# A change to a kernel

A Trainium2 kernel in raw Bass. Each change is traced through the code before it is run; then its result is given, and at the end why.

## The inputs

From the reference program:

~~~python
kernel_name = 'mk_prb_d1_jaxref_r8_3587d5'
~~~

The reference program's inputs, by name, type and shape:

~~~text
L0_attn_x: float32 [8, 1024, 128]
L0_attn_Wq: float32 [6, 128, 128]
L0_attn_bq: float32 [6, 128]
L0_attn_Wk: float32 [6, 128, 128]
L0_attn_bk: float32 [6, 128]
L0_attn_Wv: float32 [6, 128, 128]
L0_attn_bv: float32 [6, 128]
L0_attn_Wo: float32 [6, 128, 128]
L0_attn_bo: float32 [6, 128]
L0_attn_omega: float32 [6, 8, 8]
L0_attn_g1: float32 [6, 128]
L0_attn_be1: float32 [6, 128]
L0_attn_W1: float32 [6, 128, 512]
L0_attn_bf1: float32 [6, 512]
L0_attn_W2: float32 [6, 512, 128]
L0_attn_bf2: float32 [6, 128]
L0_attn_g2: float32 [6, 128]
L0_attn_be2: float32 [6, 128]
L0_ffn_weight_q: int8 [128, 128]
L0_ffn_weight_scale: float32 [128]
L0_ffn_bias: float32 [128]
~~~

## The kernel

This version passes the check below. Parts that the changes do not touch are left out, as marked.

~~~python
import concourse.bass as bass
from concourse import mybir
from contextlib import ExitStack
F32 = mybir.dt.float32
BF16 = mybir.dt.bfloat16
I8 = mybir.dt.int8
I32 = mybir.dt.int32
ALU = mybir.AluOpType
ACT = mybir.ActivationFunctionType
AX_X = mybir.AxisListType.X
P = 128
L = 6
H = 16
D = 8
M = 8
FE = 2 * M
NG = 2
CH = 4
T = CH * P
HC = P // 2
NH = 2 * CH
NB = 16
U = L * NB
D1 = D + 1
FF = 512
FB = FF // P
LN_EPS = 1e-5
ATT_EPS = 1e-6
Q_EPS = 1e-6
HEAD_SCALE = D ** -0.25
SQ_SCALE = (0.5 * D ** -0.5) ** 0.5
ROUND = 12582912.0
# ... lines 33 to 42 left out
V_BQ, V_BK, V_G1, V_BE1, V_G2, V_BE2, V_BF1 = 0, 1, 2, 3, 4, 5, 6
V_OM = V_BF1 + FB
NV = V_OM + M
R_BV, R_G1, R_BE1, R_BF2, R_G2, R_BE2, R_BON = range(7)
NR = 7
W_Q, W_K, W_V, W_O, W_1, W_2 = 0, P, 2 * P, 3 * P, 4 * P, 4 * P + FF
# ... lines 49 to 55 stand in the diff
    with ExitStack() as ctx:
        def sb(name, shape, dt=F32):
            return ctx.enter_context(nc.sbuf_tensor(name, shape, dt))
        def sem(name):
            return ctx.enter_context(nc.semaphore(name))
        cst = sb("cst", [P, C_ALL])
# ... lines 62 to 67 stand in the diff
        wi8 = sb("wi8", [P, P // 4], I32)
        wi = sb("wi", [P, P], BF16)
        x_tok = sb("x_tok", [P, NB, T])
        x_dim = sb("x_dim", [P, NB, T])
        xin = sb("xin", [P, 2, T])
        z0 = sb("z0", [P, T])
        qk = sb("qk", [P, 2, T])
        sq = sb("sq", [P, 2, T])
# ... lines 76 to 78 left out
        vbd = sb("vbd", [P, 2, CH, H, 2 * D1])
        pw = sb("pw", [P, 2, 4, T])
        cum = sb("cum", [P, 2, NH, 4 * D1])
        st = sb("st", [P, NH, NG, 8 * D1])
        rden = sb("rden", [P, 2, 2, 2 * H])
        a_tok = sb("a_tok", [P, 2, 2, P])
# ... lines 85 to 94 stand in the diff
        hs = sb("hs", [P, T])
        xs = sb("xs", [P, T])
# ... lines 97 to 113 stand in the diff
            attended den_ready rden_ready att_ready att_transposed adim_stored
# ... lines 115 to 122 stand in the diff
                self.eng = eng
            def wait(self, name, u, per, k):
                if u >= 0:
                    self.eng.wait_ge(s[name], per * u + k)
            def wait_state(self, u, k):
                if u >= 0:
                    self.eng.wait_ge(s["state_added"], (2 * NH - 1) * (u // 2) + NH * (u % 2) + k)
        def state_adds(u):
            return NH - u % 2
        class Step:
# ... lines 133 to 158 stand in the diff
            sp.dma_start(cst[:, :], const).then_inc(s["const_loaded"], 16)
# ... lines 160 to 165 stand in the diff
            load_x(0)
            load_x(1)
            def load_layer(l):
# ... lines 169 to 171 left out
                sp.dma_start(w[:, i, W_V:W_V + P], Wv[l, :, :]).then_inc(s["weights_loaded"], 16)
                sp.dma_start(r[:, i, :, :].rearrange("p a b -> p (a b)"), rows[l, :, :].to_broadcast([P, NR * P]))\
                    .then_inc(s["weights_loaded"], 16)
                sp.dma_start(w[:, i, W_O:W_O + P], Wo[l, :, :]).then_inc(s["weights_loaded"], 16)
# ... lines 176 to 215 stand in the diff
                    name, per, k = freed[before[0]]
                    ck.wait(name, before[1], per, k)
                return bank_of[what, u]
# ... lines 219 to 229 left out
            def logits(f, half):
# ... lines 231 to 252 left out
            def values_in(f):
                to = bank("v", f)
                for n in range(CH):
                    last = mm(to[:, n * P:(n + 1) * P], x_dim[:, f % NB, n * P:(n + 1) * P], weights(f, W_V),
                              start=True, stop=True)
                last.then_inc(s["v_projected"], 1)
            def transpose_keys(f, g):
                ck.wait("features_ready", f, 4, 2 * g + 2)
                to = bank(("kt0", "kt1")[g], f)
                for n in range(CH):
                    last = pe.transpose(to[:, n * P:(n + 1) * P], feat[:, f % 2, 1, g, n * P:(n + 1) * P], ident)
                last.then_inc(s["k_transposed"], 1)
# ... lines 265 to 319 left out
            def transpose_att(a):
                ck.wait("att_ready", a, 2, 2)
                to = bank("att", a)[:, :].rearrange("p (m n c i) -> p m n c i", m=2, n=2, c=2)
                for m in range(2):
                    for cp in range(2):
                        last = pe.transpose(to[:, m, :, cp, :], a_tok[:, m, cp, :], ident)
                last.then_inc(s["att_transposed"], 1)
            def project_out(b):
                ck.wait("adim_stored", b, 1, 1)
                to = bank("wo", b)
                for n in range(CH):
                    last = mm(to[:, n * P:(n + 1) * P], a_dim[:, n * P:(n + 1) * P], weights(b, W_O), start=True, stop=True)
                last.then_inc(s["o_projected"], 1)
            def transpose_z(what, u, z, ready, done):
                ck.wait(ready, u, 1, 1)
                to = bank(what, u)
                for n in range(CH):
                    last = pe.transpose(to[:, n * P:(n + 1) * P], z[:, n * P:(n + 1) * P], ident)
                last.then_inc(s[done], 1)
            def hidden(b, k):
                if k == 0:
                    ck.wait("h1_dim_ready", b, 1, 1)
                mm(bank(("h0", "h1", "h2", "h3")[k], b)[:, :], weights(b, W_1 + k * P), h1_dim[:, :], start=True, stop=True)\
                    .then_inc(s["hidden_ready"], 1)
            def feed_down(c, half):
# ... lines 345 to 347 left out
                to = bank_of["ff", c]
                for n in (2 * half, 2 * half + 1):
                    for k in range(FB):
                        last = mm(to[:, n * P:(n + 1) * P], relu[:, k, n * P:(n + 1) * P], weights(c, W_2 + k * P),
# ... lines 352 to 358 stand in the diff
                    project_out(g.b)
                if g.f is not None:
# ... lines 361 to 363 left out
                    scores(g.a, 1)
                    keys_values(g.a)
# ... lines 366 to 415 stand in the diff
                ck.wait("projected", f, 2, j + 1)
                ck.wait("logits_ready", f - 1, 4, 4)
                act.activation(qk[:, j, :], bank_of["qk"[j], f][:, :], ACT.Identity, bias=vec[:, l, V_BQ + j:V_BQ + j + 1])\
# ... lines 419 to 429 left out
            def mask_queries(f, g):
                ck.wait("features_ready", f, 4, 2 * g + 2)
                ck.wait("scores_ready", f - 1, 8, 8)
                for e in range(2):
                    act.activation(qm[:, g, e, :], feat[:, f % 2, 0, g, :], ACT.Copy, scale=cst[:, C_EVEN + e:C_EVEN + e + 1])\
                        .then_inc(s["q_masked"], 1)
            def store_keys(f, g):
# ... lines 437 to 463 stand in the diff
                    act.activation(x_dim[:, g.c % NB, :], bank_of["z2", g.c][:, :], ACT.Identity, bias=vec[:, l, V_BE2:V_BE2 + 1],
                                   scale=vec[:, l, V_G2:V_G2 + 1]).then_inc(s["xdim_stored"], 1)
                if g.pre is not None:
                    ck.wait("z0_transposed", g.pre, 1, 1)
                    act.activation(x_dim[:, g.pre, :], bank_of["x0", g.pre][:, :], ACT.Copy).then_inc(s["x0_dim"], 1)
                if g.a is not None:
# ... lines 470 to 489 stand in the diff
                                vec[:, l, V_OM:V_OM + M].unsqueeze(1).to_broadcast([P, 8, M]), ALU.mult).then_inc(s["om_ready"], 1)
            v.tensor_copy(wi[:, :], wi8[:, :].bitcast(I8)).then_inc(s["wi_ready"], 1)
            dve.wait_ge(s["vbd_set"], 1)
# ... lines 493 to 495 left out
            def norm_stats(src, i, wait_stats, s_stats, s_mv):
                for n in range(CH):
                    v.bn_stats(stats[:, i, n, :], src[:, n * P:(n + 1) * P]).then_inc(s[s_stats], 1)
                wait_stats()
                v.memset(spare[:, :], 0.0)
                for n in range(CH):
                    v.bn_aggr(mv[:, i, n, :], stats[:, i, n, :]).then_inc(s[s_mv], 1)
            def normalise(dst, src, i, signal):
                for n in range(CH):
                    last = v.tensor_scalar(dst[:, n * P:(n + 1) * P], src[:, n * P:(n + 1) * P], mv[:, i, n, 0:1],
                                           rstd[:, i, n:n + 1], ALU.subtract, ALU.mult)
                last.then_inc(s[signal], 1)
# ... lines 508 to 534 left out
            def divide(a, m):
                ck.wait("attended", a, 2, m + 1)
                acc = B[:, 0:2 * H * D1].rearrange("p (h k) -> p h k", k=D1)
                v.tensor_scalar(rden[:, m, 0, :], acc[:, :, D], ATT_EPS, None, ALU.add).then_inc(s["den_ready"], 1)
                ck.wait("den_ready", a, 2, m + 1)
                v.reciprocal(rden[:, m, 1, :], rden[:, m, 0, :]).then_inc(s["rden_ready"], 1)
                ck.wait("rden_ready", a, 2, m + 1)
# ... lines 542 to 659 stand in the diff
                return t.rearrange("p (n d) -> p n d", n=CH)
            def inv_std(i, signal_add, signal, wait_added):
                g_.tensor_tensor(vep[:, i, :], mv[:, i, :, 1], eps4, ALU.add).then_inc(s[signal_add], 1)
                wait_added()
                g_.tensor_tensor(rstd[:, i, :], vep[:, i, :], pow4, ALU.pow).then_inc(s[signal], 1)
            def normalise(dst, src, i, signal):
                for n in range(CH):
# ... lines 667 to 672 stand in the diff
                    pool.wait_ge(s["weights_loaded"], 16 * LOADS * (l + 1))
                    g_.tensor_tensor(r[:, l % 2, R_BE1, :], r[:, l % 2, R_BE1, :], r[:, l % 2, R_BF2, :], ALU.add)\
                        .then_inc(s["rows_summed"], 1)
# ... lines 676 to 697 stand in the diff
                    g_.tensor_tensor(by_chunk(hs[:, :]), by_chunk(z1[:, :]), r[:, l % 2, R_G1, :].unsqueeze(1).to_broadcast(chunks),
                                     ALU.mult).then_inc(s["h1_scaled"], 1)
                    ck.wait("h1_scaled", g.b, 1, 1)
# ... lines 701 to 745 stand in the diff
    c[:, C_ID:C_ID + P] = np.eye(P)
    c[:, C_CAUSAL:C_CAUSAL + HC] = (p[:, None] % HC <= p[None, :HC]) / FE
    head = np.arange(8 * D1) // D1
    c[:, C_STATE:C_STATE + 8 * D1] = (p[:, None] // FE == head[None, :]) / FE
# ... lines 750 to 759 left out
def kernel(**inputs):
# ... lines 761 to 763 left out
    given = {n[8:]: np.asarray(a) for n, a in inputs.items() if n.startswith("L0_attn_")}
    arrays = {f"in_{n}": np.ascontiguousarray(given[n]) for n in ["x", "Wq", "Wk", "Wv", "Wo", "W1", "W2"]}
# ... lines 766 to 769 left out
    arrays["in_vectors"] = np.ascontiguousarray(np.concatenate(
        [given["bq"][:, q_cols, None], given["bk"][:, k_cols, None]] + [given[n][:, :, None] for n in ["g1", "be1", "g2", "be2"]]
        + [given["bf1"].reshape(L, FB, P).transpose(0, 2, 1), np.tile(given["omega"], (1, H, 1))], axis=2))
    bo_next = np.concatenate([given["bo"][1:], np.zeros_like(given["bo"][:1])])
# ... lines 774 to 779 stand in the diff
    arrays["const_table"] = constants(np)
    nc = bacc.Bacc("TRN2", target_bir_lowering=False, num_devices=1)
    args = [nc.dram_tensor(n, a.shape, mybir.dt.from_np(a.dtype), kind="ExternalInput").ap() for n, a in arrays.items()]
    out = nc.dram_tensor("result", arrays["in_x"].shape, F32, kind="ExternalOutput").ap()
# ... lines 784 to 786 left out
~~~

## The check

Each version is built for the chip and then run in the instruction-level simulator with its race detector on. The run must end, and the outputs must be finite and agree with the reference within bounds. A version can fail by a data race, a semaphore race, a deadlock, NaN or inf, wrong values, a read of memory that it has not written, or a refusal by the build. The simulator fills memory that was never written with NaN and refuses most reads of bytes that still belong to an earlier tile.

## Change 1, to the kernel above

~~~diff
--- before.py
+++ after.py
@@ -49,7 +49,7 @@
 W_ALL = 4 * P + 2 * FF
 LOADS = 7
 Q_HEADS = (0, 8, 4, 12)
-def build(nc, x, Wq, Wk, Wv, Wo, W1, W2, vectors, rows, bo_first, wq_t, wscale, bias, const, out):
+def build(nc, x, Wq, Wk, Wv, Wo, W1, W2, vectors, rows, bo_first, be2_last, wq_t, wscale, bias, const, out):
     x_v = x.rearrange("b (k n p) d -> (b k) p n d", n=CH, p=P)
     out_v = out.rearrange("b (k n p) d -> (b k) p n d", n=CH, p=P)
     W2_v = W2.rearrange("l (f p) n -> l p f n", p=P)
@@ -62,6 +62,7 @@
         w = sb("w", [P, 2, W_ALL])
         r = sb("r", [P, 2, NR, P])
         bo0 = sb("bo0", [P, P])
+        q_rows = sb("q_rows", [P, 3, P])
         vec = sb("vec", [P, L, NV])
         b_sq = sb("b_sq", [P, L, 2])
         om = sb("om", [P, L, 64])
@@ -85,10 +86,10 @@
         a_dim = sb("a_dim", [P, T])
         t1 = sb("t1", [P, T])
         t2 = sb("t2", [P, T])
-        stats = sb("stats", [P, 3, CH, 6])
-        mv = sb("mv", [P, 3, CH, 2])
-        vep = sb("vep", [P, 3, CH])
-        rstd = sb("rstd", [P, 3, CH])
+        stats = sb("stats", [P, 4, CH, 6])
+        mv = sb("mv", [P, 4, CH, 2])
+        vep = sb("vep", [P, 4, CH])
+        rstd = sb("rstd", [P, 4, CH])
         spare = sb("spare", [P, 1])
         z1 = sb("z1", [P, T])
         z2 = sb("z2", [P, T])
@@ -97,17 +98,19 @@
         h1 = sb("h1", [P, 2, T])
         h1_dim = sb("h1_dim", [P, T])
         relu = sb("relu", [P, FB, T])
-        q_rows = r[:, 0, 0:2, :]
-        z, tb = z1, t2
-        qT = sq[:, 0, 0:T // 2].bitcast(BF16)
-        biased = h1_dim
-        amax = sb("amax", [P, 2, 3, CH])
-        x_last = pw[:, 0, :, :]
+        xe = sb("xe", [P, T])
+        ze = sb("ze", [P, T])
+        qe = sb("qe", [P, 2, T])
+        amax = sb("amax", [P, 3, CH])
+        qT = sb("qT", [P, T], BF16)
+        acc = qe[:, 1, :]
+        res = sb("res", [P, 2, T])
+        back = xin
         X = ctx.enter_context(nc.psum_tensor("X", [P, 4, 512], F32))
         B = ctx.enter_context(nc.psum_tensor("B", [P, 512], F32))
         G = [ctx.enter_context(nc.psum_tensor(f"G{i}", [P, 512], F32)) for i in range(3)]
         ident = cst[:, C_ID:C_ID + P]
-        names = """const_loaded rows_loaded weights_loaded rows_summed om_ready bsq_ready vbd_set cum_set
+        names = """const_loaded q_rows_summed weights_loaded rows_summed om_ready bsq_ready vbd_set cum_set
             x_loaded0 x_loaded1 stats0 mv0 vep0 rstd0 z0_ready z0_transposed x0_dim x0_tok
             projected operands_ready logits_half logits_ready features_ready q_masked v_projected v_stored
             k_transposed ktok_stored scores_ready pw_ready kv_ready state_added state_ready
@@ -115,8 +118,8 @@
             o_projected t1_ready stats1 mv1 vep1 rstd1 z1_ready z1_transposed h1_scaled h1_ready h1_dim_ready
             hidden_ready relu_ready ff_down t2_ready stats2 mv2 vep2 rstd2 z2_ready z2_transposed
             x_scaled x_stored xdim_stored
-            f_loaded0 f_loaded1 f_loaded2 f_loaded3 f_stats f_mv f_vep f_rstd f_z f_amax f_scale f_inv f_mul f_low f_q f_transposed
-            f_qT f_acc f_mm f_xsum f_bias f_out stored0 stored1 wi_ready""".split()
+            xe_loaded e_stats e_mv e_vep e_rstd ze_ready amax_ready e_scale e_inverse e_scaled e_rounded e_ready
+            e_transposed qT_ready e_product e_rescaled x_shifted e_summed e_stored0 e_stored1 back_loaded0 back_loaded1 out_stored wi_ready""".split()
         s = {n: sem(n) for n in names}
         class Clock:
             def __init__(self, eng):
@@ -133,26 +136,29 @@
             def __init__(self, i):
                 def unit(lag, end=U):
                     return i + lag if 0 <= i + lag < end else None
+                self.i = i
                 self.pre, self.f, self.a, self.b, self.c = unit(2, NB), unit(1), unit(0), unit(-1), unit(-2)
+                self.more = self.c is not None and self.c < U - NB
+            def quant(self, k):
+                e, off = divmod(self.i - 2 - k, 5)
+                return e if off == 0 and 0 <= e < NB else None
         steps = [Step(i) for i in range(-2, U + 2)]
         freed = {"wo": ("t1_ready", 1, 1), "q": ("operands_ready", 4, 2), "k": ("operands_ready", 4, 4),
                  "ff": ("t2_ready", 1, 1), "v": ("v_stored", 2, 2), "kt0": ("ktok_stored", 2, 1),
                  "kt1": ("ktok_stored", 2, 2), "z1": ("h1_dim_ready", 1, 1), "h0": ("relu_ready", 4, 1),
                  "h1": ("relu_ready", 4, 2), "h2": ("relu_ready", 4, 3), "h3": ("relu_ready", 4, 4),
-                 "z2": ("xdim_stored", 1, 1), "x0": ("x0_dim", 1, 1), "att": ("adim_stored", 1, 1)}
+                 "z2": ("xdim_stored", 1, 1), "x0": ("x0_dim", 1, 1), "att": ("adim_stored", 1, 1),
+                 "eT": ("qT_ready", 1, 1), "e": ("e_rescaled", 1, 1)}
         bank_of, tenant_before = {}, {}
         ring = []
         for g in steps:
-            for what, u in (("wo", g.b), ("q", g.f), ("k", g.f), ("ff", g.c), ("v", g.f), ("kt0", g.f), ("kt1", g.f),
-                            ("z1", g.b), ("h0", g.b), ("h1", g.b), ("h2", g.b), ("h3", g.b), ("z2", g.c),
-                            ("x0", g.pre), ("att", g.a)):
+            for what, u in (("wo", g.b), ("q", g.f), ("k", g.f), ("ff", g.c), ("v", g.f), ("eT", g.quant(4)), ("z1", g.b),
+                            ("kt0", g.f), ("kt1", g.f), ("h0", g.b), ("h1", g.b), ("h2", g.b), ("h3", g.b),
+                            ("e", g.quant(4)), ("z2", g.c if g.more else None), ("x0", g.pre), ("att", g.a)):
                 if u is not None:
                     bank_of[what, u] = G[len(ring) % 3]
                     tenant_before[what, u] = ring[-3] if len(ring) > 2 else None
                     ring.append((what, u))
-        def wait_before(eng, name, value):
-            if not (isinstance(value, int) and value == 0):
-                eng.wait_ge(s[name], value)
         block = ctx.enter_context(nc.Block())
         @block.sync
         def _(sp):
@@ -160,6 +166,10 @@
             sp.dma_start(vec[:, :, :], vectors.rearrange("l p v -> p l v")).then_inc(s["const_loaded"], 16)
             sp.dma_start(wi8[:, :], wq_t).then_inc(s["const_loaded"], 16)
             sp.dma_start(bo0[:, :], bo_first.to_broadcast([P, P])).then_inc(s["const_loaded"], 16)
+            sp.dma_start(q_rows[:, 0, :], wscale.unsqueeze(0).to_broadcast([P, P])).then_inc(s["const_loaded"], 16)
+            sp.dma_start(q_rows[:, 1, :], bias.unsqueeze(0).to_broadcast([P, P])).then_inc(s["const_loaded"], 16)
+            sp.dma_start(q_rows[:, 2, :], be2_last.to_broadcast([P, P])).then_inc(s["const_loaded"], 16)
+            ck = Clock(sp)
             def load_x(b):
                 sp.dma_start(xin[:, b % 2, :].rearrange("p (n d) -> p n d", n=CH), x_v[b, :, :, :])\
                     .then_inc(s[f"x_loaded{b % 2}"], 16)
@@ -176,40 +186,49 @@
                 sp.dma_start(w[:, i, W_1:W_1 + FF], W1[l, :, :]).then_inc(s["weights_loaded"], 16)
                 sp.dma_start(w[:, i, W_2:W_2 + FF].rearrange("p (f n) -> p f n", f=FB), W2_v[l, :, :, :])\
                     .then_inc(s["weights_loaded"], 16)
+            def blocks(t):
+                return t.rearrange("p (n d) -> p n d", n=CH)
             load_layer(0)
-            for b in range(2, NB):
-                sp.wait_ge(s["z0_ready"], b - 1)
-                load_x(b)
-            load_layer(1)
-            for l in range(2, L):
-                sp.wait_ge(s["ff_down"], (l - 1) * NB)
-                sp.wait_ge(s["x_stored"], (l - 1) * NB)
-                sp.wait_ge(s["weights_loaded"], 16 * LOADS * l)
-                load_layer(l)
-            sp.wait_ge(s["xdim_stored"], U)
-            sp.wait_ge(s["x_stored"], U)
-            sp.dma_start(q_rows[:, 0, :], wscale.unsqueeze(0).to_broadcast([P, P])).then_inc(s["rows_loaded"], 16)
-            sp.dma_start(q_rows[:, 1, :], bias.unsqueeze(0).to_broadcast([P, P])).then_inc(s["rows_loaded"], 16)
-            def f_load(b, p):
-                sp.dma_start(x_last[:, p, :].rearrange("p (n d) -> p n d", n=CH), x_v[b, :, :, :]).then_inc(s[f"f_loaded{p}"], 16)
-            def f_store(b, p):
-                sp.wait_ge(s["f_out"], b + 1)
-                sp.dma_start(out_v[b, :, :, :], relu[:, 2 * p, :].rearrange("p (n d) -> p n d", n=CH)).then_inc(s[f"stored{p}"], 16)
-            for b in range(4):
-                f_load(b, b)
-            with sp.Fori(0, NB // 4 - 1) as i:
-                for p in range(4):
-                    f_store(i * 4 + p, p % 2)
-                    f_load(i * 4 + 4 + p, p)
-            for b in range(NB - 4, NB):
-                f_store(b, b % 2)
-            for p in range(2):
-                sp.wait_ge(s[f"stored{p}"], 16 * (NB // 2))
+            for g in steps:
+                if g.pre is not None and g.pre + 1 < NB and g.pre >= 1:
+                    ck.wait("z0_ready", g.pre - 1, 1, 1)
+                    load_x(g.pre + 1)
+                if g.i == 0:
+                    load_layer(1)
+                if g.c is not None and g.c % NB == 0 and NB <= g.c < U - NB:
+                    l = g.c // NB
+                    ck.wait("ff_down", g.c - 1, 1, 1)
+                    ck.wait("x_stored", g.c - 1, 1, 1)
+                    sp.wait_ge(s["weights_loaded"], 16 * LOADS * (l + 1))
+                    load_layer(l + 1)
+                e = g.quant(0)
+                if e is not None:
+                    ck.wait("ze_ready", e - 1, 1, 1)
+                    ck.wait("x_shifted", e - 1, 1, 1)
+                    sp.dma_start(blocks(xe[:, :]), x_v[e, :, :, :]).then_inc(s["xe_loaded"], 16)
+                e = g.quant(5)
+                if e is not None:
+                    ck.wait("e_summed", e, 1, 1)
+                    sp.dma_start(out_v[e, :, :, :], blocks(res[:, e % 2, :])).then_inc(s[f"e_stored{e % 2}"], 16)
+                if g.b is not None and g.b >= U - NB:
+                    b = g.b - (U - NB)
+                    ck.wait(f"e_stored{b % 2}", b // 2, 16, 16)
+                    if b >= 2:
+                        ck.wait("x_stored", g.b - 2, 1, 1)
+                    sp.dma_start(blocks(back[:, b % 2, :]), out_v[b, :, :, :]).then_inc(s[f"back_loaded{b % 2}"], 16)
+                if g.c is not None and g.c >= U - NB:
+                    b = g.c - (U - NB)
+                    ck.wait("x_stored", g.c, 1, 1)
+                    ck.wait(f"back_loaded{b % 2}", b // 2, 16, 16)
+                    sp.dma_start(out_v[b, :, :, :], blocks(x_tok[:, b, :])).then_inc(s["out_stored"], 16)
+            sp.wait_ge(s["e_stored0"], 8 * NB)
+            sp.wait_ge(s["e_stored1"], 8 * NB)
+            sp.wait_ge(s["out_stored"], 16 * NB)
         @block.tensor
         def _(pe):
             ck = Clock(pe)
             mm = pe.matmul
-            pe.wait_ge(s["const_loaded"], 64)
+            pe.wait_ge(s["const_loaded"], 112)
             def bank(what, u):
                 before = tenant_before[what, u]
                 if before is not None:
@@ -352,7 +371,22 @@
                                   start=(k == 0), stop=(k == FB - 1))
                 if half == 1:
                     last.then_inc(s["ff_down"], 1)
+            def transpose_quantised(e):
+                ck.wait("e_ready", e, 1, 1)
+                to = bank("eT", e)
+                for n in range(CH):
+                    last = pe.transpose(to[:, n * P:(n + 1) * P], qe[:, 0, n * P:(n + 1) * P], ident)
+                last.then_inc(s["e_transposed"], 1)
+            def multiply_quantised(e):
+                ck.wait("qT_ready", e, 1, 1)
+                if e == 0:
+                    pe.wait_ge(s["wi_ready"], 1)
+                to = bank("e", e)
+                for n in range(CH):
+                    last = mm(to[:, n * P:(n + 1) * P], qT[:, n * P:(n + 1) * P], wi[:, :], start=True, stop=True)
+                last.then_inc(s["e_product"], 1)
             for g in steps:
+                e = g.quant(4)
                 if g.a is not None:
                     scores(g.a, 0)
                 if g.b is not None:
@@ -366,50 +400,40 @@
                 if g.c is not None:
                     feed_down(g.c, 0)
                 if g.f is not None:
+                    values_in(g.f)
                     logits(g.f, 0)
+                    logits(g.f, 1)
                 if g.c is not None:
                     feed_down(g.c, 1)
+                if e is not None:
+                    transpose_quantised(e)
+                if g.a is not None:
+                    attend(g.a, 0)
+                if g.b is not None:
+                    transpose_z("z1", g.b, z1, "z1_ready", "z1_transposed")
                 if g.f is not None:
-                    logits(g.f, 1)
-                if g.a is not None:
-                    attend(g.a, 0)
-                if g.f is not None:
-                    values_in(g.f)
                     transpose_keys(g.f, 0)
+                    transpose_keys(g.f, 1)
+                if g.b is not None:
+                    hidden(g.b, 0)
+                    hidden(g.b, 1)
                 if g.a is not None:
                     attend(g.a, 1)
-                if g.f is not None:
-                    transpose_keys(g.f, 1)
-                if g.b is not None:
-                    transpose_z("z1", g.b, z1, "z1_ready", "z1_transposed")
-                    for k in range(FB):
-                        hidden(g.b, k)
-                if g.c is not None:
+                if g.b is not None:
+                    hidden(g.b, 2)
+                    hidden(g.b, 3)
+                if e is not None:
+                    multiply_quantised(e)
+                if g.more:
                     transpose_z("z2", g.c, z2, "z2_ready", "z2_transposed")
                 if g.pre is not None:
                     transpose_z("x0", g.pre, z0, "z0_ready", "z0_transposed")
                 if g.a is not None:
                     transpose_att(g.a)
-            pe.wait_ge(s["xdim_stored"], U)
-            pe.wait_ge(s["wi_ready"], 1)
-            def last_pass(i):
-                pe.wait_ge(s["f_q"], i + 1)
-                wait_before(pe, "f_qT", i)
-                for n in range(CH):
-                    last = pe.transpose(G[0][:, n * P:(n + 1) * P], h1[:, 0, n * P:(n + 1) * P], ident)
-                last.then_inc(s["f_transposed"], 1)
-                pe.wait_ge(s["f_qT"], i + 1)
-                wait_before(pe, "f_acc", i * CH)
-                for n in range(CH):
-                    last = mm(G[1][:, n * P:(n + 1) * P], qT[:, n * P:(n + 1) * P], wi[:, :], start=True, stop=True)
-                last.then_inc(s["f_mm"], 1)
-            last_pass(0)
-            with pe.Fori(1, NB) as i:
-                last_pass(i)
         @block.scalar
         def _(act):
             ck = Clock(act)
-            act.wait_ge(s["const_loaded"], 64)
+            act.wait_ge(s["const_loaded"], 112)
             act.wait_ge(s["bsq_ready"], 1)
             def operands(f, j):
                 l = f // NB
@@ -437,27 +461,42 @@
                 ck.wait("k_transposed", f, 2, g + 1)
                 ck.wait("kv_ready", f - 1, 1, 1)
                 act.activation(ktok[:, g, :], bank_of[("kt0", "kt1")[g], f][:, :], ACT.Copy).then_inc(s["ktok_stored"], 1)
+            def hide(b, k):
+                ck.wait("hidden_ready", b, 4, k + 1)
+                act.activation(relu[:, k, :], bank_of[("h0", "h1", "h2", "h3")[k], b][:, :], ACT.Relu,
+                               bias=vec[:, b // NB, V_BF1 + k:V_BF1 + k + 1]).then_inc(s["relu_ready"], 1)
             for g in steps:
+                e = g.quant(4)
                 if g.f is not None:
                     operands(g.f, 0)
                     operands(g.f, 1)
                     for i in range(4):
                         features(g.f, i)
-                    for i in range(NG):
-                        mask_queries(g.f, i)
-                        store_keys(g.f, i)
+                if e is not None:
+                    ck.wait("e_transposed", e, 1, 1)
+                    ck.wait("e_product", e - 1, 1, 1)
+                    act.activation(qT[:, :], bank_of["eT", e][:, :], ACT.Copy).then_inc(s["qT_ready"], 1)
+                if g.f is not None:
+                    mask_queries(g.f, 0)
                 if g.b is not None:
                     l = g.b // NB
                     ck.wait("z1_transposed", g.b, 1, 1)
                     ck.wait("hidden_ready", g.b - 1, 4, 4)
                     act.activation(h1_dim[:, :], bank_of["z1", g.b][:, :], ACT.Identity, bias=vec[:, l, V_BE1:V_BE1 + 1],
                                    scale=vec[:, l, V_G1:V_G1 + 1]).then_inc(s["h1_dim_ready"], 1)
+                if g.f is not None:
+                    store_keys(g.f, 0)
+                    store_keys(g.f, 1)
+                if g.b is not None:
                     ck.wait("ff_down", g.b - 1, 1, 1)
-                    for k in range(FB):
-                        ck.wait("hidden_ready", g.b, 4, k + 1)
-                        act.activation(relu[:, k, :], bank_of[("h0", "h1", "h2", "h3")[k], g.b][:, :], ACT.Relu,
-                                       bias=vec[:, l, V_BF1 + k:V_BF1 + k + 1]).then_inc(s["relu_ready"], 1)
-                if g.c is not None:
+                    hide(g.b, 0)
+                    hide(g.b, 1)
+                if g.f is not None:
+                    mask_queries(g.f, 1)
+                if g.b is not None:
+                    hide(g.b, 2)
+                    hide(g.b, 3)
+                if g.more:
                     l = g.c // NB
                     ck.wait("z2_transposed", g.c, 1, 1)
                     ck.wait("v_projected", g.c, 1, 1)
@@ -470,20 +509,13 @@
                     ck.wait("att_transposed", g.a, 1, 1)
                     ck.wait("o_projected", g.a - 1, 1, 1)
                     act.activation(a_dim[:, :], bank_of["att", g.a][:, :], ACT.Copy).then_inc(s["adim_stored"], 1)
-            def last_pass(i):
-                act.wait_ge(s["f_transposed"], i + 1)
-                wait_before(act, "f_mm", i)
-                act.activation(qT, G[0][:, :], ACT.Copy).then_inc(s["f_qT"], 1)
-            last_pass(0)
-            with act.Fori(1, NB) as i:
-                last_pass(i)
         @block.vector
         def _(dve):
             v = nc.vector
             ck = Clock(dve)
             v.memset(vbd[:, :, :, :, :].rearrange("p a n h k -> p (a n h k)"), 0.0).then_inc(s["vbd_set"], 1)
             v.memset(cum[:, 0, 0, :], 0.0).then_inc(s["cum_set"], 1)
-            dve.wait_ge(s["const_loaded"], 64)
+            dve.wait_ge(s["const_loaded"], 112)
             v.tensor_scalar(b_sq[:, :, :], vec[:, :, V_BQ:V_BQ + 2], SQ_SCALE, None, ALU.mult).then_inc(s["bsq_ready"], 1)
             for l in range(L):
                 v.tensor_tensor(om[:, l, :].rearrange("p (a m) -> p a m", m=M), cst[:, C_OM:C_OM + 64].rearrange("p (a m) -> p a m", m=M),
@@ -542,118 +574,111 @@
                 ck.wait("att_transposed", a - 1, 1, 1)
                 v.tensor_tensor(a_tok[:, m, :, :].rearrange("p c (h k) -> p (c h) k", k=D), acc[:, :, 0:D],
                                 rden[:, m, 1, :].unsqueeze(2).to_broadcast([P, 2 * H, D]), ALU.mult).then_inc(s["att_ready"], 1)
+            def add_rest(b):
+                ck.wait("o_projected", b, 1, 1)
+                ck.wait("z1_ready", b - 1, 1, 1)
+                if b < NB:
+                    ck.wait("x0_tok", b, 1, 1)
+                else:
+                    ck.wait("x_stored", b - NB, 1, 1)
+                v.tensor_tensor(t1[:, :], bank_of["wo", b][:, :], x_tok[:, b % NB, :], ALU.add).then_inc(s["t1_ready"], 1)
+            def add_hidden(c):
+                ck.wait("ff_down", c, 1, 1)
+                ck.wait("h1_ready", c, 1, 1)
+                ck.wait("z2_ready", c - 1, 1, 1)
+                v.tensor_tensor(t2[:, :], bank_of["ff", c][:, :], h1[:, c % 2, :], ALU.add).then_inc(s["t2_ready"], 1)
+            def store_values(f):
+                ck.wait("v_projected", f, 1, 1)
+                ck.wait("attended", f - 2, 2, 2)
+                if f % NB == 0:
+                    dve.wait_ge(s["weights_loaded"], 16 * LOADS * (f // NB + 1))
+                    dve.wait_ge(s["vbd_set"], 3)
+                for c in range(2):
+                    part = slice(HC * c, HC * (c + 1))
+                    v.tensor_tensor(vbd[part, f % 2, :, :, c * D1:c * D1 + D],
+                                    bank_of["v", f][part, :].rearrange("p (n h k) -> p n h k", n=CH, h=H),
+                                    r[part, f // NB % 2, R_BV, :].rearrange("p (h k) -> p h k", h=H).unsqueeze(1)
+                                    .to_broadcast([HC, CH, H, D]), ALU.add).then_inc(s["v_stored"], 1)
+            def quantise_scale(e):
+                ck.wait("ze_ready", e, 1, 1)
+                v.tensor_reduce(amax[:, 0, :], ze[:, :].rearrange("p (n d) -> p n d", n=CH), AX_X, ALU.max,
+                                apply_absolute_value=True).then_inc(s["amax_ready"], 1)
+                ck.wait("amax_ready", e, 1, 1)
+                v.tensor_scalar(amax[:, 1, :], amax[:, 0, :], Q_EPS, 1.0 / 127.0, ALU.max, ALU.mult).then_inc(s["e_scale"], 1)
+                ck.wait("e_scale", e, 1, 1)
+                v.reciprocal(amax[:, 2, :], amax[:, 1, :]).then_inc(s["e_inverse"], 1)
+                ck.wait("e_inverse", e, 1, 1)
+                for n in range(CH):
+                    last = v.tensor_scalar(qe[:, 0, n * P:(n + 1) * P], ze[:, n * P:(n + 1) * P], amax[:, 2, n:n + 1], ROUND,
+                                           ALU.mult, ALU.add)
+                last.then_inc(s["e_scaled"], 1)
+            def quantise_round(e):
+                ck.wait("e_scaled", e, 1, 1)
+                ck.wait("e_summed", e - 1, 1, 1)
+                v.tensor_scalar(qe[:, 1, :], qe[:, 0, :], -ROUND, 127.0, ALU.add, ALU.min).then_inc(s["e_rounded"], 1)
+                ck.wait("e_rounded", e, 1, 1)
+                v.tensor_scalar(qe[:, 0, :], qe[:, 1, :], -128.0, None, ALU.max).then_inc(s["e_ready"], 1)
+            def rescale(e):
+                ck.wait("e_product", e, 1, 1)
+                ck.wait("e_summed", e - 1, 1, 1)
+                for n in range(CH):
+                    last = v.scalar_tensor_tensor(acc[:, n * P:(n + 1) * P], bank_of["e", e][:, n * P:(n + 1) * P],
+                                                  amax[:, 1, n:n + 1], q_rows[:, 0, :], ALU.mult, ALU.mult)
+                last.then_inc(s["e_rescaled"], 1)
             for g in steps:
                 if g.a is not None:
                     mask_scores(g.a, 0)
                 if g.b is not None:
-                    ck.wait("o_projected", g.b, 1, 1)
-                    ck.wait("z1_ready", g.b - 1, 1, 1)
-                    if g.b < NB:
-                        ck.wait("x0_tok", g.b, 1, 1)
-                    else:
-                        ck.wait("x_stored", g.b - NB, 1, 1)
-                    v.tensor_tensor(t1[:, :], bank_of["wo", g.b][:, :], x_tok[:, g.b % NB, :], ALU.add).then_inc(s["t1_ready"], 1)
+                    add_rest(g.b)
+                    ck.wait("t1_ready", g.b, 1, 1)
+                    norm_stats(t1, 1, lambda: ck.wait("stats1", g.b, 4, 4), "stats1", "mv1")
                 if g.a is not None:
                     mask_scores(g.a, 1)
                     add_states(g.a)
                 if g.b is not None:
-                    ck.wait("t1_ready", g.b, 1, 1)
-                    norm_stats(t1, 1, lambda: ck.wait("stats1", g.b, 4, 4), "stats1", "mv1")
+                    ck.wait("rstd1", g.b, 1, 1)
+                    ck.wait("z1_transposed", g.b - 1, 1, 1)
+                    ck.wait("h1_scaled", g.b - 1, 1, 1)
+                    normalise(z1, t1, 1, "z1_ready")
                 if g.pre is not None:
                     dve.wait_ge(s[f"x_loaded{g.pre % 2}"], 16 * (g.pre // 2 + 1))
                     ck.wait("z0_ready", g.pre - 1, 1, 1)
                     norm_stats(xin[:, g.pre % 2, :], 0, lambda: ck.wait("stats0", g.pre, 4, 4), "stats0", "mv0")
                 if g.c is not None:
-                    ck.wait("ff_down", g.c, 1, 1)
-                    ck.wait("h1_ready", g.c, 1, 1)
-                    ck.wait("z2_ready", g.c - 1, 1, 1)
-                    v.tensor_tensor(t2[:, :], bank_of["ff", g.c][:, :], h1[:, g.c % 2, :], ALU.add).then_inc(s["t2_ready"], 1)
+                    add_hidden(g.c)
+                if g.f is not None:
+                    store_values(g.f)
                 if g.a is not None:
                     divide(g.a, 0)
-                if g.b is not None:
-                    ck.wait("rstd1", g.b, 1, 1)
-                    ck.wait("z1_transposed", g.b - 1, 1, 1)
-                    ck.wait("h1_scaled", g.b - 1, 1, 1)
-                    normalise(z1, t1, 1, "z1_ready")
-                if g.f is not None:
-                    ck.wait("v_projected", g.f, 1, 1)
-                    ck.wait("attended", g.f - 2, 2, 2)
-                    if g.f % NB == 0:
-                        dve.wait_ge(s["weights_loaded"], 16 * LOADS * (g.f // NB + 1))
-                        dve.wait_ge(s["vbd_set"], 3)
-                    for c in range(2):
-                        part = slice(HC * c, HC * (c + 1))
-                        v.tensor_tensor(vbd[part, g.f % 2, :, :, c * D1:c * D1 + D],
-                                        bank_of["v", g.f][part, :].rearrange("p (n h k) -> p n h k", n=CH, h=H),
-                                        r[part, g.f // NB % 2, R_BV, :].rearrange("p (h k) -> p h k", h=H).unsqueeze(1)
-                                        .to_broadcast([HC, CH, H, D]), ALU.add).then_inc(s["v_stored"], 1)
                 if g.c is not None:
                     ck.wait("t2_ready", g.c, 1, 1)
                     norm_stats(t2, 2, lambda: ck.wait("stats2", g.c, 4, 4), "stats2", "mv2")
-                if g.a is not None:
-                    divide(g.a, 1)
-                if g.c is not None:
                     ck.wait("rstd2", g.c, 1, 1)
-                    ck.wait("z2_transposed", g.c - 1, 1, 1)
+                    if g.c <= U - NB:
+                        ck.wait("z2_transposed", g.c - 1, 1, 1)
                     ck.wait("x_scaled", g.c - 1, 1, 1)
                     normalise(z2, t2, 2, "z2_ready")
-            dve.wait_ge(s["xdim_stored"], U)
-            dve.wait_ge(s["x_stored"], U)
-            dve.wait_ge(s["rows_loaded"], 32)
-            def block_stats(i, p):
-                i, p = i + p // 4, p % 4
-                wait_before(dve, "f_mv", i * 16 + 4 * p)
-                dve.wait_ge(s[f"f_loaded{p}"], i * 16 + 16)
-                norm_stats(x_last[:, p, :], p % 2, lambda: dve.wait_ge(s["f_stats"], i * 16 + 4 * p + 4), "f_stats", "f_mv")
-            def quantise(i, p):
-                k, h = i * 4 + p, p % 2
-                dve.wait_ge(s["f_rstd"], k + 1)
-                for n in range(CH):
-                    last = v.tensor_scalar(z[:, n * P:(n + 1) * P], x_last[:, p, n * P:(n + 1) * P],
-                                           mv[:, h, n, 0:1], rstd[:, h, n:n + 1], ALU.subtract, ALU.mult)
-                last.then_inc(s["f_z"], 1)
-                dve.wait_ge(s["f_z"], k + 1)
-                v.tensor_reduce(amax[:, h, 0, :], z[:, :].rearrange("p (n d) -> p n d", n=CH), AX_X, ALU.max,
-                                apply_absolute_value=True).then_inc(s["f_amax"], 1)
-                dve.wait_ge(s["f_amax"], k + 1)
-                v.tensor_scalar(amax[:, h, 1, :], amax[:, h, 0, :], Q_EPS, 1.0 / 127.0, ALU.max, ALU.mult).then_inc(s["f_scale"], 1)
-                dve.wait_ge(s["f_scale"], k + 1)
-                v.reciprocal(amax[:, h, 2, :], amax[:, h, 1, :]).then_inc(s["f_inv"], 1)
-                dve.wait_ge(s["f_inv"], k + 1)
-                for n in range(CH):
-                    last = v.tensor_scalar(t1[:, n * P:(n + 1) * P], z[:, n * P:(n + 1) * P], amax[:, h, 2, n:n + 1], ROUND,
-                                           ALU.mult, ALU.add)
-                last.then_inc(s["f_mul"], 1)
-                dve.wait_ge(s["f_mul"], k + 1)
-                v.tensor_scalar(tb[:, :], t1[:, :], -ROUND, 127.0, ALU.add, ALU.min).then_inc(s["f_low"], 1)
-                dve.wait_ge(s["f_low"], k + 1)
-                wait_before(dve, "f_transposed", k)
-                v.tensor_scalar(h1[:, 0, :], tb[:, :], -128.0, None, ALU.max).then_inc(s["f_q"], 1)
-            def rescale(i, p):
-                k = i * 4 + p
-                dve.wait_ge(s["f_mm"], k + 1)
-                wait_before(dve, "f_bias", k)
-                for n in range(CH):
-                    v.scalar_tensor_tensor(hs[:, n * P:(n + 1) * P], G[1][:, n * P:(n + 1) * P], amax[:, p % 2, 1, n:n + 1],
-                                           q_rows[:, 0, :], ALU.mult, ALU.mult).then_inc(s["f_acc"], 1)
-            def last_pass(i, first=False, final=False):
-                for p in range(4):
-                    if not (final and p == 3):
-                        block_stats(i, p + 1)
-                    quantise(i, p)
-                    if not (first and p == 0):
-                        rescale(i, p - 1)
-            block_stats(0, 0)
-            last_pass(0, first=True)
-            with dve.Fori(1, NB // 4 - 1) as i:
-                last_pass(i)
-            last_pass(NB // 4 - 1, final=True)
-            rescale(NB // 4 - 1, 3)
+                if g.a is not None:
+                    divide(g.a, 1)
+                e = g.quant(0)
+                if e is not None:
+                    ck.wait("xe_loaded", e, 16, 16)
+                    ck.wait("ze_ready", e - 1, 1, 1)
+                    norm_stats(xe, 3, lambda: ck.wait("e_stats", e, 4, 4), "e_stats", "e_mv")
+                e = g.quant(2)
+                if e is not None:
+                    quantise_scale(e)
+                e = g.quant(3)
+                if e is not None:
+                    quantise_round(e)
+                e = g.quant(4)
+                if e is not None:
+                    rescale(e)
         @block.gpsimd
         def _(pool):
             g_ = nc.gpsimd
             ck = Clock(pool)
-            pool.wait_ge(s["const_loaded"], 64)
+            pool.wait_ge(s["const_loaded"], 112)
             eps4, pow4 = cst[:, C_EPS:C_EPS + CH], cst[:, C_POW:C_POW + CH]
             chunks = [P, CH, P]
             def by_chunk(t):
@@ -667,6 +692,7 @@
                     last = g_.tensor_scalar(dst[:, n * P:(n + 1) * P], src[:, n * P:(n + 1) * P], mv[:, i, n, 0:1],
                                             rstd[:, i, n:n + 1], ALU.subtract, ALU.mult)
                 last.then_inc(s[signal], 1)
+            g_.tensor_tensor(q_rows[:, 1, :], q_rows[:, 1, :], q_rows[:, 2, :], ALU.add).then_inc(s["q_rows_summed"], 1)
             for g in steps:
                 if g.f is not None and g.f % NB == 0:
                     l = g.f // NB
@@ -676,22 +702,9 @@
                     g_.tensor_tensor(r[:, l % 2, R_BE2, :], r[:, l % 2, R_BE2, :], r[:, l % 2, R_BON, :], ALU.add)\
                         .then_inc(s["rows_summed"], 1)
                 if g.b is not None:
+                    l = g.b // NB
                     ck.wait("mv1", g.b, 4, 4)
                     inv_std(1, "vep1", "rstd1", lambda: ck.wait("vep1", g.b, 1, 1))
-                if g.pre is not None:
-                    ck.wait("mv0", g.pre, 4, 4)
-                    inv_std(0, "vep0", "rstd0", lambda: ck.wait("vep0", g.pre, 1, 1))
-                    ck.wait("rstd0", g.pre, 1, 1)
-                    ck.wait("z0_transposed", g.pre - 1, 1, 1)
-                    normalise(z0, xin[:, g.pre % 2, :], 0, "z0_ready")
-                    ck.wait("z0_ready", g.pre, 1, 1)
-                    g_.tensor_tensor(by_chunk(x_tok[:, g.pre, :]), by_chunk(z0[:, :]), bo0[:, :].unsqueeze(1).to_broadcast(chunks),
-                                     ALU.add).then_inc(s["x0_tok"], 1)
-                if g.c is not None:
-                    ck.wait("mv2", g.c, 4, 4)
-                    inv_std(2, "vep2", "rstd2", lambda: ck.wait("vep2", g.c, 1, 1))
-                if g.b is not None:
-                    l = g.b // NB
                     ck.wait("z1_ready", g.b, 1, 1)
                     pool.wait_ge(s["rows_summed"], 2 * l + 2)
                     ck.wait("h1_ready", g.b - 1, 1, 1)
@@ -701,45 +714,51 @@
                     ck.wait("t2_ready", g.b - 2, 1, 1)
                     g_.tensor_tensor(by_chunk(h1[:, g.b % 2, :]), by_chunk(hs[:, :]),
                                      r[:, l % 2, R_BE1, :].unsqueeze(1).to_broadcast(chunks), ALU.add).then_inc(s["h1_ready"], 1)
+                if g.pre is not None:
+                    ck.wait("mv0", g.pre, 4, 4)
+                    inv_std(0, "vep0", "rstd0", lambda: ck.wait("vep0", g.pre, 1, 1))
+                    ck.wait("rstd0", g.pre, 1, 1)
+                    ck.wait("z0_transposed", g.pre - 1, 1, 1)
+                    ck.wait("x0_tok", g.pre - 1, 1, 1)
+                    normalise(z0, xin[:, g.pre % 2, :], 0, "z0_ready")
                 if g.c is not None:
                     l = g.c // NB
+                    ck.wait("mv2", g.c, 4, 4)
+                    inv_std(2, "vep2", "rstd2", lambda: ck.wait("vep2", g.c, 1, 1))
                     ck.wait("z2_ready", g.c, 1, 1)
                     ck.wait("x_stored", g.c - 1, 1, 1)
                     g_.tensor_tensor(by_chunk(xs[:, :]), by_chunk(z2[:, :]), r[:, l % 2, R_G2, :].unsqueeze(1).to_broadcast(chunks),
                                      ALU.mult).then_inc(s["x_scaled"], 1)
                     ck.wait("x_scaled", g.c, 1, 1)
                     ck.wait("t1_ready", g.c, 1, 1)
-                    g_.tensor_tensor(by_chunk(x_tok[:, g.c % NB, :]), by_chunk(xs[:, :]),
-                                     r[:, l % 2, R_BE2, :].unsqueeze(1).to_broadcast(chunks), ALU.add).then_inc(s["x_stored"], 1)
-            pool.wait_ge(s["rows_loaded"], 32)
-            def row_scale(k, p):
-                pool.wait_ge(s["f_mv"], k * 4 + 4)
-                inv_std(p % 2, "f_vep", "f_rstd", lambda: pool.wait_ge(s["f_vep"], k + 1))
-            def result(k, p):
-                g_.tensor_tensor(relu[:, 2 * (p % 2) + 1, :], x_last[:, p, :], x_tok[:, k, :], ALU.add).then_inc(s["f_xsum"], 1)
-                pool.wait_ge(s["f_acc"], k * 4 + 4)
-                wait_before(pool, "f_out", k)
-                g_.tensor_tensor(by_chunk(biased[:, :]), by_chunk(hs[:, :]), q_rows[:, 1, :].unsqueeze(1).to_broadcast(chunks),
-                                 ALU.add).then_inc(s["f_bias"], 1)
-                pool.wait_ge(s["f_bias"], k + 1)
-                pool.wait_ge(s["f_xsum"], k + 1)
-                if not isinstance(k, int):
-                    pool.wait_ge(s[f"stored{p % 2}"], (k - p) * 8 + 16 * (p // 2))
-                elif k >= 2:
-                    pool.wait_ge(s[f"stored{p % 2}"], 16 * (k // 2))
-                g_.tensor_tensor(relu[:, 2 * (p % 2), :], relu[:, 2 * (p % 2) + 1, :], biased[:, :], ALU.add).then_inc(s["f_out"], 1)
-            def last_pass(i, first=False, final=False):
-                for p in range(4):
-                    if not (final and p == 3):
-                        row_scale(i * 4 + p + 1, p + 1)
-                    if not (first and p == 0):
-                        result(i * 4 + p - 1 if p or isinstance(i, int) else (i - 1) * 4 + 3, (p - 1) % 4)
-            row_scale(0, 0)
-            last_pass(0, first=True)
-            with pool.Fori(1, NB // 4 - 1) as i:
-                last_pass(i)
-            last_pass(NB // 4 - 1, final=True)
-            result(NB - 1, 3)
+                    if g.more:
+                        g_.tensor_tensor(by_chunk(x_tok[:, g.c % NB, :]), by_chunk(xs[:, :]),
+                                         r[:, l % 2, R_BE2, :].unsqueeze(1).to_broadcast(chunks), ALU.add).then_inc(s["x_stored"], 1)
+                    else:
+                        ck.wait(f"back_loaded{g.c % 2}", (g.c - (U - NB)) // 2, 16, 16)
+                        g_.tensor_tensor(x_tok[:, g.c % NB, :], xs[:, :], back[:, g.c % 2, :], ALU.add).then_inc(s["x_stored"], 1)
+                if g.pre is not None:
+                    ck.wait("z0_ready", g.pre, 1, 1)
+                    g_.tensor_tensor(by_chunk(x_tok[:, g.pre, :]), by_chunk(z0[:, :]), bo0[:, :].unsqueeze(1).to_broadcast(chunks),
+                                     ALU.add).then_inc(s["x0_tok"], 1)
+                e = g.quant(1)
+                if e is not None:
+                    ck.wait("e_mv", e, 4, 4)
+                    inv_std(3, "e_vep", "e_rstd", lambda: ck.wait("e_vep", e, 1, 1))
+                    ck.wait("e_rstd", e, 1, 1)
+                    ck.wait("e_scaled", e - 1, 1, 1)
+                    normalise(ze, xe, 3, "ze_ready")
+                    if e == 0:
+                        pool.wait_ge(s["q_rows_summed"], 1)
+                    if e >= 2:
+                        ck.wait(f"e_stored{e % 2}", e // 2 - 1, 16, 16)
+                    g_.tensor_tensor(by_chunk(res[:, e % 2, :]), by_chunk(xe[:, :]), q_rows[:, 1, :].unsqueeze(1).to_broadcast(chunks),
+                                     ALU.add).then_inc(s["x_shifted"], 1)
+                e = g.quant(5)
+                if e is not None:
+                    ck.wait("e_rescaled", e, 1, 1)
+                    ck.wait("x_shifted", e, 1, 1)
+                    g_.tensor_tensor(res[:, e % 2, :], res[:, e % 2, :], acc[:, :], ALU.add).then_inc(s["e_summed"], 1)
 def constants(np):
     c = np.zeros((P, C_ALL), np.float32)
     p = np.arange(P)
@@ -774,6 +793,7 @@
     arrays["in_rows"] = np.ascontiguousarray(np.concatenate(
         [given[n] for n in ["bv", "g1", "be1", "bf2", "g2", "be2"]] + [bo_next], axis=1)[:, None, :])
     arrays["in_bo_first"] = np.ascontiguousarray(given["bo"][0:1])
+    arrays["in_be2_last"] = np.ascontiguousarray(given["be2"][L - 1:L])
     arrays["in_weight_q"] = np.ascontiguousarray(np.asarray(inputs["L0_ffn_weight_q"]).T).view(np.int32)
     arrays["in_weight_scale"] = np.ascontiguousarray(inputs["L0_ffn_weight_scale"])
     arrays["in_bias"] = np.ascontiguousarray(inputs["L0_ffn_bias"])
~~~

### Trace

1. The diff in order.
 - Signature: new `be2_last`. Buffers: `q_rows` [P,3,P]; `stats`/`mv`/`vep`/`rstd` grow to 4 rows; `xe`, `ze`, `qe`, `qT`, `res` become own tensors; `acc` is `qe[:,1]`, `back` is `xin`.
 - Semaphores `f_*` go, `e_*` come. `quant(k)` spreads 16 quantised units over the steps.
 - G ring: `eT`, `e` added, order changed, `z2` only while `more`.
 - sync: one step loop, result staged through `out_v`, read into `back`.
 - tensor: order changed, `transpose_quantised`, `multiply_quantised`. scalar: `hide`, split masks, `qT` copy.
 - vector: helpers, new order, quantise steps. gpsimd: `h1` earlier, `x0_tok` later, last layer adds `back`. Host: `in_be2_last`.

2. Constants. Seven DMAs now increment `const_loaded`: `cst`, `vec`, `wi8`, `bo0` and three rows, 7*16 = 112. All four compute engines wait 112. Pool sums row 1 and row 2 after it; its first reader waits `q_rows_summed`. The host dict order bo_first, be2_last, weight_q, weight_scale, bias, const matches the signature.

3. Space. Known bytes: `w` 12288, `r` 7168, `x_tok` and `x_dim` 65536, `pw` 16384, `vbd` 9216, `relu` 8192. New tensors: `q_rows` 1536, `xe` and `ze` 4096, `qe` 4096, `qT` 1024, `res` 4096, about 14.8 KB. The declarations in lines 76 to 78 are left out. With feature, masked and key buffers inferred from their indices (16384, 8192, 4096), the sum comes near 211.5 KB against about 208 KiB. That is tight but appears to fit; the exact total cannot be formed.

4. Schedule. `quant(k)` gives e at i = 2+k+5e. For e=0: load i=2, normalise 3, scale 4, round 5, PE 6, sum and store 7. For e=15: 77 to 82. Steps reach 97, so all 16 run.

5. Can layer 1 weights fill the wait for layer 0? `load_layer(1)` is issued at i=0, after `load_x(3)` waits `z0_ready` 2. Pool signals that at i=-1, where f=0, and the same step first waits `weights_loaded` 112. Layer 0 is therefore complete before layer 1 starts. Later, c=16 gives l=1, waits `ff_down` 16, `x_stored` 16, `weights_loaded` 224, then loads layer 2. The mix of increments is excluded.

6. Input loads. pre=1 waits `z0_ready` 1 and loads unit 2 into half 0. pre=14 waits 14 and loads unit 15. Unit 2 is needed at i=0, one step later.

7. Does `xe` get overwritten early? The DMA for e waits `ze_ready` and `x_shifted` for e-1. Pool waited `e_mv` before `ze`, so the bn_stats reads are finished too. `ze` is rewritten only after `e_scaled` e-1, which follows the amax reduction.

8. `qe`. `quantise_scale(e+1)` writes half 0 with no wait on `e_transposed`. `rescale(e)` came earlier on the same engine and waited `e_product`; PE reached that after `qT_ready`, which ACT gave after `e_transposed`. Half 1: `quantise_round(e)` and `rescale(e)` both wait `e_summed` e-1, pool's last read of `acc`. `rescale(e)` also follows `e_ready` through `e_product`. `amax` is reused at i=9+5e, after its read at 6+5e: `quantise_scale(e+1)` waits `ze_ready`, which Pool gives for e+1 only after it waited `e_rescaled` of e. The sharing is ordered.

9. `res` and DRAM. For e=2, `ck.wait(f"e_stored0", 0, 16, 16)` waits 16, the store of e=0 at step 7. The read of `out_v[b]` starts at i=81+b: b=0 waits 16, b=15 waits e_stored1 at 7*16+16=128. The final store of unit b waits `back_loaded`, so neither write after read nor write after write on DRAM is open. The last counts 8*16=128 each and 256 are reached.

10. `back` is `xin`. Are old `xin` readers finished at i=81? `x_stored` waits `t1_ready`, which waited `x0_tok` and thus `z0_ready` of every unit below 16. For b=2 the load waits `x_stored` of unit 80, the reader of half 0.

11. Can SP and Pool wait in a circle? At i=82 SP waits `e_summed` of 15, loads back 1, then waits `x_stored` of c=80. Pool at i=82 needs back 0, loaded at i=81, and `e_rescaled` 15 from i=81. At i=83 it needs back 1, already issued. No cycle.

12. Ring order. PE takes wo, q, k, ff, v, eT, z1, kt0, kt1, h0 to h3, e, z2, x0, att, the same as the list. Without e: ff, v, z1, kt0; kt0 waits `t2_ready`, kt1 waits `v_stored`, h0 waits `h1_dim_ready`, h1 waits the first key copy, h2 the second, h3 waits relu 1. ACT issues h1_dim, both key copies, two hides, mask, two hides, which serves each in turn. With e, z1 waits `t2_ready`; DVE adds t2 after normalising z1, without waiting for its transpose. e waits relu 2 and z2 waits relu 3. At i=81 to 82, wo can follow `e`, freed by `e_rescaled` at the end of the DVE step.

13. DVE and Pool. `normalise(z1)` needs `rstd1`, Pool's first unit work. `rstd2` needs Pool past `z0_transposed` pre-1 and `x0_tok` pre-1, both from the previous step. `divide(a,0)` precedes the `rstd2` wait, so PE's second attend is not held by it. z2 at c=80 still waits `z2_transposed` 80; beyond that no transpose reads z2 and `x_scaled` guards it.

14. `values_in` now precedes `logits`. Its printed body has no wait for `W_V`. Does some wait stand before it? The projection lines and `logits` are left out, so this is unresolved; `x_dim` is read by the earlier projections as well.

15. Values. Last layer: `xs` + (x + bias + be2 of layer 5 + product). The old row added be2 plus a zero `bo_next`; the sums agree up to rounding order. The Trainium skill's warning that DRAIN does not order a same-engine read after write is met: `e_scaled`, `e_rounded`, `amax_ready` are each waited on.

16. Forecast: no printed fault stands. The riskiest new access is the read of `out_v[b]` into `back`, closed by the `e_stored` wait and by `x_stored` of g.b-2. What remains is the tight space and the hidden wait for `W_V`.

Verdict before the run: it passes the check (chance of passing: 79 in 100).

### Result

The version passed the check. It also gave the right result on a Trainium2 chip.

## Why change 1 passed

A near version failed with a semaphore race:

~~~text
SemaphoreRace: Pool (I-54437) waits for semaphore $182 back_loaded >= 32, which can be met by SP (I-224) (incremented it to 32) and also by SP (I-230) (incremented it to 48): on hardware the wait may pass after either.
~~~

From that version to this one (the hunks that bear on the fault; one other is left out):

~~~diff
--- before.py
+++ after.py
@@ -120,5 +120,5 @@
             x_scaled x_stored xdim_stored
             xe_loaded e_stats e_mv e_vep e_rstd ze_ready amax_ready e_scale e_inverse e_scaled e_rounded e_ready
-            e_transposed qT_ready e_product e_rescaled x_shifted e_summed e_stored back_loaded out_stored wi_ready""".split()
+            e_transposed qT_ready e_product e_rescaled x_shifted e_summed e_stored0 e_stored1 back_loaded0 back_loaded1 out_stored wi_ready""".split()
         s = {n: sem(n) for n in names}
         class Clock:
@@ -210,17 +210,18 @@
                 if e is not None:
                     ck.wait("e_summed", e, 1, 1)
-                    sp.dma_start(out_v[e, :, :, :], blocks(res[:, e % 2, :])).then_inc(s["e_stored"], 16)
+                    sp.dma_start(out_v[e, :, :, :], blocks(res[:, e % 2, :])).then_inc(s[f"e_stored{e % 2}"], 16)
                 if g.b is not None and g.b >= U - NB:
                     b = g.b - (U - NB)
-                    ck.wait("e_stored", b, 16, 16)
+                    ck.wait(f"e_stored{b % 2}", b // 2, 16, 16)
                     if b >= 2:
                         ck.wait("x_stored", g.b - 2, 1, 1)
-                    sp.dma_start(blocks(back[:, b % 2, :]), out_v[b, :, :, :]).then_inc(s["back_loaded"], 16)
+                    sp.dma_start(blocks(back[:, b % 2, :]), out_v[b, :, :, :]).then_inc(s[f"back_loaded{b % 2}"], 16)
                 if g.c is not None and g.c >= U - NB:
                     b = g.c - (U - NB)
                     ck.wait("x_stored", g.c, 1, 1)
-                    ck.wait("back_loaded", b, 16, 16)
+                    ck.wait(f"back_loaded{b % 2}", b // 2, 16, 16)
                     sp.dma_start(out_v[b, :, :, :], blocks(x_tok[:, b, :])).then_inc(s["out_stored"], 16)
-            sp.wait_ge(s["e_stored"], 16 * NB)
+            sp.wait_ge(s["e_stored0"], 8 * NB)
+            sp.wait_ge(s["e_stored1"], 8 * NB)
             sp.wait_ge(s["out_stored"], 16 * NB)
         @block.tensor
@@ -735,5 +736,5 @@
                                          r[:, l % 2, R_BE2, :].unsqueeze(1).to_broadcast(chunks), ALU.add).then_inc(s["x_stored"], 1)
                     else:
-                        ck.wait("back_loaded", g.c - (U - NB), 16, 16)
+                        ck.wait(f"back_loaded{g.c % 2}", (g.c - (U - NB)) // 2, 16, 16)
                         g_.tensor_tensor(x_tok[:, g.c % NB, :], xs[:, :], back[:, g.c % 2, :], ALU.add).then_inc(s["x_stored"], 1)
                 if g.pre is not None:
~~~

The weakest place is the pair of read-back DMAs. Loads b=1 and b=2 can be in flight together: at i=83 SP issues load 2 after `ck.wait("x_stored", g.b - 2, 1, 1)`, which proves only that unit 80 finished and so only that load 0 landed.

In the near version both loads raise one `back_loaded`. Pool's wait for b=1 is 16*1+16 = 32. The message names exactly this: 32 is met by SP (I-224), likely load 1, and also by SP (I-230), likely load 2, which took the count to 48. Load 2's increments could fill the count while part of load 1 is missing.

Here `then_inc(s[f"back_loaded{b % 2}"], 16)` separates them. Load 2 raises `back_loaded0` and load 1 raises `back_loaded1`, so Pool's wait for b=1 is `back_loaded1` >= 16. Load 3 is the next on that semaphore. It waits for `x_stored` of unit 81, which Pool signals only after that wait passed.

The deciding rule is in the message and in the Trainium skill's DMA page: two DMAs in flight that share a semaphore can fill each other's count when a wait asks for less than their full sum, since up to 16 engines finish independently. The ordering comes from the code. The near version on a chip: not run.

The trace in hindsight. The forecast was right. Steps 9 and 10 came closest to the deciding place: 9 counted the `e_stored` waits (16, 128), and 10 gave "For b=2 the load waits `x_stored` of unit 80". Neither asked whether loads 1 and 2 could fill one count. Step 5 asked that question only for `weights_loaded`, so the split by parity was never given as the reason for safety.

Step 3 inferred the feature, masked and key buffers from their indices, and its space doubt is settled by the build. Step 14 rested on left-out lines; the pass shows no fault there, without showing which wait covers `W_V`.

To carry over. When a change adds DMAs whose completions are counted on a semaphore, check each wait: it is safe if it asks for the sum of all DMAs that raise that semaphore, as the 112 of `const_loaded` does, or if the next DMA on it is issued only after the awaited one is proved complete; here one semaphore per buffer half achieves the second.
